# A change to a kernel

A Trainium2 kernel in raw Bass. Each change is traced through the code before it is run; then its result is given, and at the end why.

## The inputs

The reference program's inputs, by name, type and shape:

~~~text
x: float32 [64, 128, 256]
ctx_1024: float32 [64, 128, 256]
mask_Bx1xSxS2_ik1: int32 [64, 1, 128, 128]
L0_attn_Wq: float32 [256, 1024]
L0_attn_Wk: float32 [256, 1024]
L0_attn_Wv: float32 [256, 1024]
L0_attn_Wo: float32 [1024, 256]
L0_attn_rel_bias: float32 [32, 16]
L0_attn_h_bias: float32 [32, 16]
L0_attn_v_bias: float32 [32, 16]
L0_xattn_w_q: float32 [256, 256]
L0_xattn_w_k: float32 [256, 256]
L0_xattn_w_v: float32 [256, 256]
L0_xattn_w_o: float32 [256, 256]
L0_ffn_Ws: float32 [256, 8]
L0_ffn_bs: float32 [8]
L0_ffn_W1: float32 [8, 256, 1024]
L0_ffn_b1: float32 [8, 1024]
L0_ffn_W2: float32 [8, 1024, 256]
L0_ffn_b2: float32 [8, 256]
L1_attn_W_qkv: float32 [256, 768]
L1_attn_b_qkv: float32 [768]
L1_attn_W_proj: float32 [256, 256]
L1_attn_b_proj: float32 [256]
L1_xattn_W_out: float32 [256, 256]
L1_xattn_b_out: float32 [256]
L1_ffn_gate_w: float32 [16, 256]
L1_ffn_w_gate: float32 [16, 256, 128]
L1_ffn_w_up: float32 [16, 256, 128]
L1_ffn_w_down: float32 [16, 128, 256]
L1_ffn_sw_gate: float32 [256, 128]
L1_ffn_sw_up: float32 [256, 128]
L1_ffn_sw_down: float32 [128, 256]
~~~

## The kernel

This version passes the check below. Parts that the changes do not touch are left out, as marked.

~~~python
from contextlib import ExitStack
import concourse.bass as bass
from concourse import mybir
from concourse.alu_op_type import AluOpType as ALU
ACT = mybir.ActivationFunctionType
AX = mybir.AxisListType
F32 = mybir.dt.float32
BF16 = mybir.dt.bfloat16
I32 = mybir.dt.int32
U32 = mybir.dt.uint32
P = 128
NB = 64
D = 256
DC = D // P
UNITS = NB // 2
HEADS = 16
GH = 8
# ... lines 18 to 20 left out
class Steps:
# ... lines 22 to 27 left out
    def count(self, kind, ahead=0, scale=1):
        base = scale * (self.n.get(kind, 0) + ahead)
        if self.i is None:
            return base
        return self.i * (scale * self.per.get(kind, 0)) + base
    def half(self, kind, which):
        base = (self.n.get(kind, 0) + 1 - which) // 2
        if self.i is None:
            return base
        return self.i * (self.per.get(kind, 0) // 2) + base
# ... lines 38 to 58 left out
class Semaphores:
# ... lines 60 to 63 left out
    def __call__(self, n):
        self.made.append(self.nc.alloc_semaphore(name=f"{self.tag}_{n}"))
# ... lines 66 to 70 left out
class Phase:
# ... lines 72 to 74 left out
    def sb(self, n, shape, dt=F32):
        return self.ctx.enter_context(self.nc.sbuf_tensor(f"{self.tag}_{n}", shape, dt))
    def pb(self, n, shape=(P, 512), dt=F32):
        return self.ctx.enter_context(self.nc.psum_tensor(f"{self.tag}_{n}", list(shape), dt))
    def sem(self, n):
        return self.semaphores(n)
def wait(eng, sem, value):
    if isinstance(value, int) and value <= 0:
        return
    eng.wait_ge(sem, value)
def token_rows(t, first, n):
    return t[bass.ds(first, n), :, :].rearrange("b p c -> p b c")
def attention_phase(nc, tag, kind, x_in, x_out, ctx_in, mask_in, ident, w, bias, qmask):
    own = kind == "self"
    HD = 64 if own else 16
# ... lines 90 to 155 stand in the diff
        if s[0] in MISC:
            k.append("MISC")
        k += ["LINK"] * {"LN1": 2, "V": 1}.get(s[0], 0)
        return k
# ... lines 160 to 167 stand in the diff
            return ctx.enter_context(nc.sbuf_tensor(f"{tag}_{n}", shape, dt))
        def pb(n):
            return ctx.enter_context(nc.psum_tensor(f"{tag}_{n}", [P, 512], F32))
        xs = [sb(f"xs{u}", [P, 2, D]) for u in range(2)]
        xres = [sb(f"xres{b}", [P, D]) for b in range(2)]
# ... lines 173 to 184 left out
        else:
# ... lines 186 to 188 left out
            vv = [sb(f"v{u}", [P, 2, D]) for u in range(2)] if kind == "project" else cs
            maskraw = sb("maskraw", [P, 2, P], I32)
            maskadd = [sb(f"maskadd{u}", [P, 2, P]) for u in range(2)]
        if kind == "project":
# ... lines 193 to 199 stand in the diff
        oT = sb("oT", [P, OC, P])
        s_ps = [[pb(f"s{g}{j}") for j in range(2)] for g in range(2)]
        t_ps = [pb(f"t{j}") for j in range(npt)]
        m_ps = [pb(f"m{j}") for j in range(nmisc)]
# ... lines 204 to 207 left out
        s_xres = [sem(f"xres_loaded{b}") for b in range(2)]
        s_out = [sem(f"x_stored{b}") for b in range(2)]
        s_scores = sem("scores_made")
        s_less = sem("score_heads_biased")
        s_exp = sem("prob_heads_made")
        s_pt = sem("prob_halves_transposed")
        s_ptc = sem("prob_halves_copied")
        s_pv = sem("group_outputs_made")
        s_on = sem("group_outputs_normed")
        s_mfull = [sem(f"misc{j}_full") for j in range(nmisc)]
        s_mfree = [sem(f"misc{j}_free") for j in range(nmisc)]
# ... lines 219 to 231 left out
        def misc_made(wk, back=1):
            n = wk.n["MISC"] - back
            m = n % nmisc
            if nmisc == 1:
                return 0, wk.count("MISC", 1 - back)
            base = n // 2 + 1
            return m, base if wk.i is None else wk.i * (wk.per["MISC"] // 2) + base
        def kj(h):
            return (h // 2, h % 2) if own else (h % 4, h // 4)
        with nc.Block() as block:
            @block.sync
            def _(sp):
                def emit(wk, s):
                    if s[0] == "LN1":
                        u = s[1]
                        wait(sp, s_ln, wk.count("LN1", -1))
                        sp.dma_start(xs[u][:, :, :], token_rows(x_in, wk.count("LN1", scale=2), 2)).then_inc(s_x[u], 16)
                        if not own:
                            wait(sp, s_mkd, wk.count("LN1"))
# ... lines 251 to 257 stand in the diff
            @block.gpsimd
            def _(pool):
                nc.gpsimd.memset(power[:, :], -0.5).then_inc(s_pow, 1)
                pool.wait_ge(s_pow, 1)
# ... lines 262 to 279 stand in the diff
                        m, n = misc_made(wk)
# ... lines 281 to 301 stand in the diff
                        wait(pe, s_less, wk.count("S", -1, GH))
                        for kk in range(4):
                            for j in range(2):
                                rows = slice(64 * j, 64 * j + 64)
                                cols = slice(P * b, P * b + P)
                                if own:
# ... lines 308 to 313 left out
                    elif k == "T":
                        g, half = s[2], s[3]
                        wait(pe, s_exp, wk.count("T", 1, 4))
                        wait(pe, s_ptc, wk.count("T", 1 - npt))
# ... lines 318 to 320 left out
                    elif k == "V":
                        u, g = s[1], s[2]
                        wait(pe, s_ptc, wk.count("T"))
                        wait(pe, s_on, wk.count("V"))
# ... lines 325 to 329 left out
                        mm.then_inc(s_pv, 1)
                    elif k == "LNT":
                        m = begin(wk)
                        wait(pe, s_ln, wk.count("LNT", 1))
# ... lines 334 to 337 left out
                    elif k == "CT":
                        m = begin(wk)
                        u = s[1]
                        wait(pe, s_c[u], 16 * (wk.half("CT", u) + 1))
                        for c in range(DC):
                            for b in range(2):
                                mm = nc.tensor.transpose(m_ps[m][:, D * c + P * b:D * c + P * b + P], cs[u][:, b, P * c:P * c + P], ident)
# ... lines 345 to 353 stand in the diff
                                wt = lambda c: w["qkv"][:, c, P * ch:P * ch + P]
                            else:
                                wt = lambda c: w[k][:, c, P * c2:P * c2 + P]
                            src = cT if k == "KP" else xnT
                            for c in range(DC):
                                mm = nc.tensor.matmul(m_ps[m][:, D * c2:D * c2 + D], wt(c), src[:, c, :],
                                                      start=(c == 0), stop=(c == DC - 1))
                        mm.then_inc(s_mfull[m], 1)
                    elif k == "VP":
# ... lines 363 to 369 left out
                        else:
                            for b in range(2):
                                for c in range(DC):
                                    mm = nc.tensor.matmul(m_ps[m][:, D * b:D * b + D], cT[:, c, P * b:P * b + P], w["VP"][:, c, :],
                                                          start=(c == 0), stop=(c == DC - 1))
# ... lines 375 to 393 stand in the diff
                        mm.then_inc(s_mfull[m], 1)
                    ran(wk, s)
                run_units(pe, emit, kinds, pre, first, body, turns, last, post)
            def full(wk, eng, s):
                m, used = misc(wk)
                eng.wait_ge(s_mfull[m], used + 1)
                return m
            @block.scalar
            def _(act):
# ... lines 403 to 413 stand in the diff
                        nc.scalar.activation(probT[half][:, :, :].rearrange("p h q -> p (h q)"), t_ps[half % npt][:, :], ACT.Copy).then_inc(s_ptc, 1)
                    elif k == "LNT" and kind != "plain":
                        m = full(wk, act, s)
                        nc.scalar.activation(xnT[:, :, :].rearrange("p c t -> p (c t)"), m_ps[m][:, :], ACT.Copy).then_inc(s_mfree[m], 1)
                    elif k == "CT":
                        m = full(wk, act, s)
                        dst = cT if kind == "project" else kT[s[1]]
                        nc.scalar.activation(dst[:, :, :].rearrange("p c t -> p (c t)"), m_ps[m][:, :], ACT.Copy).then_inc(s_mfree[m], 1)
                    elif k == "VP" and own:
                        m = full(wk, act, s)
                        b, j = s[2] // 2, s[2] % 2
                        nc.scalar.activation(vv[s[1]][:, b, 512 * j:512 * j + 512], m_ps[m][:, :], ACT.Copy).then_inc(s_mfree[m], 1)
                    elif k == "OT":
                        m = full(wk, act, s)
                        c0, n = (4 * s[2], 4) if own else (0, 2)
                        nc.scalar.activation(oT[:, c0:c0 + n, :].rearrange("p c t -> p (c t)"), m_ps[m][:, 0:P * n], ACT.Copy).then_inc(s_mfree[m], 1)
# ... lines 430 to 432 left out
            def _(dve):
# ... lines 434 to 436 left out
                def link(wk, ins, nth):
                    ins.then_inc(s_chain, 1)
                    hold(s_chain, wk.count("LINK", nth))
                def emit(wk, s):
                    k = s[0]
                    if k == "S":
                        u, g = s[1], s[2]
                        hold(s_scores, wk.count("S", 1))
                        for h in range(GH):
# ... lines 446 to 450 left out
                            nc.vector.tensor_tensor_reduce(out=prob[g % 2][:, h, :], in0=s_ps[g % 2][j][:, P * kk:P * kk + P], in1=add,
                                                           scale=-scale, scalar=BIG, op0=ALU.add, op1=ALU.min,
                                                           accum_out=nmax[g % 2][:, h:h + 1]).then_inc(s_less, 1)
# ... lines 454 to 474 left out
                    elif k == "QK":
                        m = full(wk, dve, s)
                        t, ch = divmod(2 * s[2], 8)
                        dst = (qT, kT)[t][s[1]]
                        nc.vector.tensor_copy(dst[:, ch:ch + 2, :].rearrange("p c t -> p (c t)"), m_ps[m][:, :]).then_inc(s_mfree[m], 1)
                    elif k == "QP" or k == "LNT" and kind == "plain":
# ... lines 481 to 484 left out
                        ins.then_inc(s_mfree[m], 1)
                    elif k == "KP":
                        m = full(wk, dve, s)
                        nc.vector.tensor_copy(kT[s[1]][:, :, :].rearrange("p c t -> p (c t)"), m_ps[m][:, :]).then_inc(s_mfree[m], 1)
                    elif k == "VP" and not own:
                        m = full(wk, dve, s)
                        nc.vector.tensor_copy(vv[s[1]][:, :, :].rearrange("p c t -> p (c t)"), m_ps[m][:, :]).then_inc(s_mfree[m], 1)
                    elif k == "V":
# ... lines 493 to 499 stand in the diff
                        inv = rinv[g % 2][:, :].unsqueeze(2).to_broadcast([P, GH, HD])
                        nc.vector.tensor_tensor(dst, src, inv, ALU.mult).then_inc(s_on, 1)
                    elif k == "WO":
                        m = full(wk, dve, s)
                        b = s[1]
                        if kind == "plain":
                            wait(dve, s_xb[b], wk.half("WO", b) + 1)
                        else:
                            wait(dve, s_xres[b], 16 * (wk.half("WO", b) + 1))
                        wait(dve, s_out[b], 16 * wk.half("WO", b))
                        nc.vector.tensor_tensor(xout[b][:, :], m_ps[m][:, 0:D], xres[b][:, :], ALU.add).then_inc(s_mfree[m], 1)
                    ran(wk, s)
                run_units(dve, emit, kinds, pre, first, body, turns, last, post)
def bias_phase(nc, onehot_in, tables_in, bias):
    KB = 8
    ROWS = 32
    NT = ROWS * len(tables_in)
    W3 = 3 * HEADS
    with ExitStack() as ctx:
        onehot = ctx.enter_context(nc.sbuf_tensor("bias_onehot", [NT, P, P], BF16))
# ... lines 520 to 525 left out
        made = ctx.enter_context(nc.semaphore("bias_made"))
# ... lines 527 to 529 left out
            def _(sp):
                for t, src in enumerate(tables_in):
                    sp.dma_start(table[ROWS * t:ROWS * t + ROWS, :], src).then_inc(loaded, 16)
                sp.dma_start(onehot[:, :, :], onehot_in).then_inc(loaded, 16)
# ... lines 534 to 550 left out
            def _(pe):
                pe.wait_ge(split, 5)
                for b in range(P // KB):
                    if b >= 2:
                        pe.wait_ge(summed, b - 1)
                    for k in range(KB):
                        mm = nc.tensor.matmul(ps[b % 2][:, W3 * k:W3 * k + W3], onehot[:, KB * b + k, :],
                                              parts[:, :, :].rearrange("p n h -> p (n h)"), start=True, stop=True)
                    mm.then_inc(made, 1)
def linear_phase(nc, x_in, x_out, ident, w_in, b_in, const):
    NX = 4
    HC = 8
    with ExitStack() as ctx:
        ph = Phase(nc, ctx, "linear")
        sb, pb, sem = ph.sb, ph.pb, ph.sem
# ... lines 566 to 604 left out
        def unit(t, nxt):
            u, j = t % 2, t % NX
            norm, (lnt, q, k0, k1) = prepare(t + 1)
            if not nxt:
                return [("KV0", u), ("KV1", u), ("AT0", u, j), ("AT1", u, j)]
            return norm + [("KV0", u), lnt, ("KV1", u), q, ("AT0", u, j), k0, ("AT1", u, j), k1]
        pre = sum(prepare(0), [])
        first = sum((unit(t, True) for t in range(NX)), [])
        body = first
        turns = UNITS // NX - 2
        last = sum((unit(t, t < NX - 1) for t in range(NX)), [])
# ... lines 616 to 623 left out
        with nc.Block() as block:
# ... lines 625 to 631 left out
                def emit(wk, s):
                    if s[0] == "LN1":
                        wait(sp, s_sum, wk.count("LN1", 1 - NX, 2))
                        sp.dma_start(xs[s[1]][:, :, :], token_rows(x_in, wk.count("LN1", scale=2), 2)).then_inc(s_x[s[1]], 16)
                    ran(wk, s)
# ... lines 637 to 641 left out
                def emit(wk, s):
                    if s[0] == "LN1":
                        pool.wait_ge(s_var, wk.count("LN1", 1))
                        nc.gpsimd.tensor_tensor(rstd[:, :], var[:, :], power[:, :], ALU.pow).then_inc(s_rstd, 1)
                    if s[0] in ("AT0", "AT1"):
                        b = int(s[0][2])
                        pool.wait_ge(s_sum, wk.count(s[0], 1, 2) - 1 + b)
                        pool.sem_inc(s_fence, 1)
                        pool.dma_start(token_rows(x_out, wk.count(s[0], 0, 2) + b, 1).rearrange("p b c -> p (b c)"),
                                       xo[b][:, :]).then_inc(s_out[b], 16)
                    ran(wk, s)
# ... lines 653 to 713 left out
            def _(dve):
# ... lines 715 to 722 left out
                def link(wk, ins, nth):
                    ins.then_inc(s_chain, 1)
                    hold(s_chain, wk.count("LINK", nth))
                def emit(wk, s):
# ... lines 727 to 772 left out
                    elif k in ("AT0", "AT1"):
# ... lines 774 to 778 left out
                        ins = nc.vector.tensor_tensor(att[b][:, :].rearrange("p (c h d) -> p c h d", c=DC, h=HC),
# ... lines 780 to 787 left out
def route_phase(nc, x_in, xn_out, ident, ws_in, bs_in, const, prob, index, value, n_exp, cap):
    Q = 4
    NU = NB // Q
    E = n_exp
# ... lines 792 to 795 left out
    with ExitStack() as ctx:
        ph = Phase(nc, ctx, "route")
        sb, pb, sem = ph.sb, ph.pb, ph.sem
# ... lines 799 to 824 left out
        def unit(u, nxt):
            return ([("LN1", 1 - u)] if nxt else []) + [("LN2", u), ("T", u), ("L", u)]
        pre, first = [("LN1", 0)], unit(0, True) + unit(1, True)
        body = first
        turns, last = NU // 2 - 2, unit(0, True) + unit(1, False)
# ... lines 830 to 842 left out
                def emit(wk, s):
                    k = s[0]
                    if k == "LN1":
                        u = s[1]
                        wait(sp, s_ln, wk.count(k, -1))
                        sp.dma_start(xs[u][:, :, :], token_rows(x_in, wk.count(k, 0, Q), Q)).then_inc(s_x[u], 16)
                    ran(wk, s)
# ... lines 850 to 855 left out
                def emit(wk, s):
                    k = s[0]
                    if k == "LN1":
                        pool.wait_ge(s_var, wk.count(k, 1))
                        nc.gpsimd.tensor_tensor(rstd[s[1]][:, :], var[:, :], power[:, :], ALU.pow).then_inc(s_rstd, 1)
                    if k == "LN2":
                        u = s[1]
                        pool.wait_ge(s_ln, wk.count(k, 1))
                        pool.sem_inc(s_fence, 1)
                        pool.dma_start(token_rows(xn_out, wk.count(k, 0, Q), Q), xn[u][:, :, :]).then_inc(s_st[u], 16)
                    ran(wk, s)
# ... lines 867 to 893 left out
            def _(act):
                def emit(wk, s):
                    k = s[0]
                    if k == "T":
                        for c in range(DC):
                            act.wait_ge(s_t, wk.count(k, 0, 2) + (c + 1))
                            nc.scalar.activation(xnT[:, c, :, :].rearrange("p b t -> p (b t)"), tps[c][:, :], ACT.Copy).then_inc(s_tc, 1)
                    ran(wk, s)
                run_units(act, emit, kinds, pre, first, body, turns, last, [])
# ... lines 903 to 905 left out
                def link(wk, ins, nth):
                    ins.then_inc(s_chain, 1)
                    dve.wait_ge(s_chain, wk.count("LINK", nth))
                    dve.sem_inc(s_fence, 1)
# ... lines 910 to 955 left out
        before = sb("before", [P, E, NB])
# ... lines 957 to 959 left out
        slot = sb("slot", [P, E, NB], I32)
# ... lines 961 to 980 left out
        with nc.Block() as block:
            @block.scalar
            def _(act):
                act.wait_ge(s_exl, 1)
                nc.scalar.activation(ex[:, :, :], less[:, :, :], ACT.Exp).then_inc(s_exd, 1)
# ... lines 986 to 1012 left out
            def _(dve):
# ... lines 1014 to 1077 left out
                for n in range(3):
                    ins = nc.vector.tensor_tensor(rhs[:, :, :, 2 + n, :], hot, pparts[n][:, :, :].unsqueeze(3).to_broadcast([P, NB, E, HI]), ALU.mult)
# ... lines 1080 to 1094 left out
def expert_phase(nc, x_rows, xn_rows, ident, w1_in, b1_in, w2_in, b2_in, index, value, n_exp, cap, F):
    E, FC = n_exp, F // P
    NH = cap // P
    TC = NH // 2
    with ExitStack() as ctx:
        ph = Phase(nc, ctx, "expert")
        sb, pb, sem = ph.sb, ph.pb, ph.sem
# ... lines 1102 to 1124 left out
        def tile(t, prev, nxt_tile, nxt_expert):
            u, half = (t // 2) % 2, t % 2
# ... lines 1127 to 1138 left out
        pre = [("GATHER", 0), ("LDW", 0), ("GT", 0, 0)]
        first = sum((tile(t, t > 0, True, True) for t in range(4)), [])
        body = sum((tile(t, True, True, True) for t in range(4)), [])
        turns = (2 * E - 8) // 4
        last = sum((tile(t, True, t < 3, t < 2) for t in range(4)), [])
        post = [("Y", 1, 1, k) for k in range(TC)]
        def kinds(s):
            return [s[0]]
        with nc.Block() as block:
            @block.sync
            def _(sp):
                def emit(wk, s):
                    if s[0] == "LDW":
                        u = s[1]
                        wait(sp, s_yb, wk.count("Y"))
                        e = wk.count("LDW")
                        sp.dma_start(w1[u][:, :, :], w1_in[bass.ds(e, 1), :, :].rearrange("a (c p) f -> p (a c) f", p=P)).then_inc(s_w[u], 16)
                        sp.dma_start(w2[u][:, :, :], w2_in[bass.ds(e, 1), :, :].rearrange("a (c p) f -> p (a c) f", p=P)).then_inc(s_w[u], 16)
                        sp.dma_start(b2[u][:, :], b2_in[bass.ds(e, 1), :].to_broadcast([P, D])).then_inc(s_w[u], 16)
                        sp.dma_start(b1[u][:, :], b1_in[bass.ds(e, 1), :, :].rearrange("a p f -> p (a f)")).then_inc(s_w[u], 16)
                    wk.done(s[0])
                run_units(sp, emit, kinds, pre, first, body, turns, last, post)
            @block.gpsimd
            def _(pool):
# ... lines 1163 to 1169 left out
                def emit(wk, s):
# ... lines 1171 to 1180 left out
                    elif k == "Y":
                        u, half, j = s[1:]
# ... lines 1183 to 1194 left out
            def _(pe):
                def emit(wk, s):
                    k = s[0]
                    if k == "GT":
                        u, half = s[1:]
# ... lines 1200 to 1206 left out
                    elif k == "H":
                        u, half, f = s[1:]
# ... lines 1209 to 1217 left out
                    elif k == "Y":
                        u, half, j = s[1:]
# ... lines 1220 to 1236 left out
            def _(act):
                def emit(wk, s):
# ... lines 1239 to 1243 left out
                    elif k == "H":
                        u, half, f = s[1:]
                        act.wait_ge(s_h, wk.count(k, 1))
                        nc.scalar.activation(hT[half][:, f, :], hps[f % 4][:, 0:TC * P], ACT.Gelu_apprx_tanh,
                                             bias=b1[u][:, f:f + 1]).then_inc(s_hc, 1)
# ... lines 1249 to 1251 left out
            def _(dve):
                def emit(wk, s):
# ... lines 1254 to 1256 left out
                    elif k == "Y":
                        u, half, j = s[1:]
# ... lines 1259 to 1269 left out
    E = a["L1_ffn_w_gate"].shape[0]
    with nc.Block() as block:
        @block.sync
        def _(sp):
            for t, routed, shared in ((wg, "L1_ffn_w_gate", "L1_ffn_sw_gate"), (wu, "L1_ffn_w_up", "L1_ffn_sw_up")):
                for c in range(DC):
                    sp.dma_start(t[:, c, 0:E, :], a[routed][:, P * c:P * c + P, :].rearrange("e p h -> p e h")).then_inc(loaded, 16)
                    sp.dma_start(t[:, c, E, :], a[shared][P * c:P * c + P, :]).then_inc(loaded, 16)
            sp.dma_start(wd[:, 0:E, :], a["L1_ffn_w_down"].rearrange("e h d -> h e d")).then_inc(loaded, 16)
            sp.dma_start(wd[:, E, :], a["L1_ffn_sw_down"]).then_inc(loaded, 16)
    return 16 * 10
def moe_phase(nc, x_in, x_out, ident, gate_in, wg, wu, wd, w_loaded, w_count, n_exp):
    E, Q = n_exp, 4
    X = E + 1
    NT = NB // Q
    TOP = 8
    TINY = 1e-12
    with ExitStack() as ctx:
        ph = Phase(nc, ctx, "moe")
        sb, pb, sem = ph.sb, ph.pb, ph.sem
# ... lines 1290 to 1338 left out
        def tile(u, prev, nxt):
            s = []
            for e in range(X):
                s.append(("GU", u, e))
                if e > 0:
                    s.append(("DN", u, e - 1))
                elif prev:
                    s.append(("DN", 1 - u, X - 1))
                if nxt:
# ... lines 1348 to 1356 stand in the diff
        parity = lambda u, e: (u + e) % 2
        def kinds(s):
            return [s[0]] + ["LINK"] * LINKS.get(s[0], 0)
        def ran(wk, s):
            for k in kinds(s):
                wk.done(k)
        with nc.Block() as block:
            @block.sync
            def _(sp):
                sp.dma_start(gate[:, :], gate_in).then_inc(s_gw, 16)
                def emit(wk, s):
                    if s[0] == "LN1":
                        u = s[1]
                        wait(sp, s_acc, wk.count("DN", -(X + 1)))
                        sp.dma_start(xs[u][:, :, :], token_rows(x_in, wk.count("LN1", 0, Q), Q)).then_inc(s_x[u], 16)
                    ran(wk, s)
                run_units(sp, emit, kinds, pre, first, body, turns, last, post)
# ... lines 1374 to 1470 left out
            def _(dve):
# ... lines 1472 to 1482 left out
                def link(wk, ins, nth):
                    ins.then_inc(s_chain, 1)
                    hold(s_chain, wk.count("LINK", nth))
                def emit(wk, s):
# ... lines 1487 to 1529 left out
                    elif k == "DN":
# ... lines 1531 to 1536 left out
                        if e < X - 1:
                            base = xs[u] if e == 0 else acc[u]
                            for b in range(Q):
                                ins = nc.vector.scalar_tensor_tensor(acc[u][:, b, :], dps[b // 2][:, D * (b % 2):D * (b % 2) + D],
                                                                     comb[u][:, b, e:e + 1], base[:, b, :], ALU.mult, ALU.add)
                        else:
                            for j in range(2):
                                ins = nc.vector.tensor_tensor(acc[u][:, 2 * j:2 * j + 2, :].rearrange("p b d -> p (b d)"), dps[j][:, :],
                                                              acc[u][:, 2 * j:2 * j + 2, :].rearrange("p b d -> p (b d)"), ALU.add)
                        ins.then_inc(s_acc, 1)
                    ran(wk, s)
                    if k == "DN" and s[2] == 0:
                        wk.done("ZERO")
# ... lines 1550 to 1571 stand in the diff
            return c.enter_context(nc.sbuf_tensor(n, shape, dt))
        ident = sb("ident", [P, P])
        qmask = sb("qmask", [P, 4])
        w_sem = ctx.enter_context(nc.semaphore("consts_loaded"))
        with ExitStack() as inner:
            qkv = sb("wqkv", [P, DC, 3072], c=inner)
            wo = sb("wo", [P, 8, D], c=inner)
            bias = sb("bias", [P, HEADS, P], c=inner)
            with nc.Block() as block:
                @block.sync
                def _(sp):
                    sp.dma_start(ident[:, :], a["eye"]).then_inc(w_sem, 16)
                    sp.dma_start(qmask[:, :], a["head_rows"]).then_inc(w_sem, 16)
                    for n, name in enumerate(("L0_attn_Wq", "L0_attn_Wk", "L0_attn_Wv")):
                        sp.dma_start(qkv[:, :, 1024 * n:1024 * n + 1024], a[name].rearrange("(c p) n -> p c n", p=P)).then_inc(w_sem, 16)
# ... lines 1587 to 1595 stand in the diff
            for k in ("QP", "KP", "VP", "o"):
                xw[k] = sb(f"xw_{k}", [P, DC, D], c=inner)
            with nc.Block() as block:
                @block.sync
                def _(sp):
# ... lines 1601 to 1609 stand in the diff
        rows = lambda t: t.rearrange("b p d -> (b p) d")
        with ExitStack() as inner:
            prob = sb("prob", [P, NB, E0], c=inner)
            index = sb("index", [P, E0, CAP // P], U32, c=inner)
            value = sb("value", [P, E0, CAP // P], c=inner)
            route_phase(nc, x2, xn3, ident[:, :], a["L0_ffn_Ws"], a["L0_ffn_bs"], a, prob, index, value, E0, CAP)
# ... lines 1616 to 1627 stand in the diff
            pw = {"o": sb("pw_o", [P, DC, D], c=inner), "bout": sb("pw_bout", [P, D], c=inner)}
            with nc.Block() as block:
                @block.sync
                def _(sp):
# ... lines 1632 to 1647 stand in the diff
    rp = np.abs(rel)
    f = np.maximum(rp, 1).astype(np.float32)
    large = exact + (np.log(f / np.float32(exact)) / np.float32(np.log(far / exact)) * np.float32(nb - exact)).astype(np.int32)
# ... lines 1651 to 1657 stand in the diff
    ids = [buckets(k - q), buckets(q % 32 - k % 32), buckets(q // per - k // per)]
    onehot = np.zeros((96, P, P), np.float32)
    for t, b in enumerate(ids):
        for r in range(32):
            onehot[32 * t + r] = (b == r).T
# ... lines 1663 to 1674 stand in the diff
    import concourse.bacc as bacc
    from concourse.bass_utils import run_bass_kernel_spmd
    nc = bacc.Bacc("TRN2", target_bir_lowering=False, num_devices=1)
    arrays = {k: np.ascontiguousarray(v) for k, v in inputs.items()}
    for k in ("L1_attn_W_proj", "L1_attn_b_proj"):
        arrays.pop(k)
    for k in "qkvo":
        arrays[f"xw_{k}T"] = np.ascontiguousarray(arrays.pop(f"L0_xattn_w_{k}").T)
    arrays["xw_out"] = np.ascontiguousarray(arrays.pop("L1_xattn_W_out").T)
    b1 = arrays.pop("L0_ffn_b1")
    arrays["ffn_b1"] = np.ascontiguousarray(b1.reshape(b1.shape[0], -1, P).transpose(0, 2, 1))
# ... lines 1686 to 1691 stand in the diff
~~~

## The check

Each version is built for the chip and then run in the instruction-level simulator with its race detector on. The run must end, and the outputs must be finite and agree with the reference within bounds. A version can fail by a data race, a semaphore race, a deadlock, NaN or inf, wrong values, a read of memory that it has not written, or a refusal by the build. The simulator fills memory that was never written with NaN and refuses most reads of bytes that still belong to an earlier tile.

## Change 1, to the kernel above

~~~diff
--- before.py
+++ after.py
@@ -90,66 +90,62 @@
     CW = GH * HD // P
     OC = HEADS * HD // P
     scale = 1.0 if own else (0.25 if kind == "project" else 1.0 / 16.0)
-    npt, nmisc = (1, 2) if own else (2, 1)
+    npt, nmisc = 1, 2
     def unit(u, prev, nxt):
         o = 1 - u
-        pv = (o, 3)
-        mid = lambda g: (u, g)
-        f = {}
+        steps = []
         if own:
-            f[0] = [[], [], [], [("LNT", o), ("QK", o, 0), ("QK", o, 1)]]
-            f[1] = [[("QK", o, 2)], [("QK", o, 3)], [], [("QK", o, 4)]]
-            f[2] = [[("QK", o, 5)], [("QK", o, 6)], [("QK", o, 7)], [("VP", o, 0)]]
-            f[3] = [[("VP", o, 1)], [("VP", o, 2)], [("VP", o, 3)], []]
+            f = [[[("VP", u, 0), ("VP", u, 1)], [("VP", u, 2)], [("VP", u, 3)]],
+                 [[("LNT", o)], [("QK", o, 0)], [("QK", o, 1), ("QK", o, 2)]],
+                 [[("QK", o, 3)], [("QK", o, 4)], [("QK", o, 5)]],
+                 [[("QK", o, 6), ("QK", o, 7)], [], []]]
         elif kind == "project":
-            f[0] = [[], [], [], [("LNT", o)]]
-            f[1] = [[], [], [], [("QP", o)]]
-            f[2] = [[("CT", o)], [], [], [("KP", o)]]
-            f[3] = [[], [("VP", o, 0)], [], []]
+            f = [[[("VP", u, 0)], [], []], [[("LNT", o)], [], [("QP", o)]],
+                 [[], [("CT", o)], []], [[("KP", o)], [], []]]
         else:
-            f[0] = [[], [], [], [("LNT", o)]]
-            f[1] = [[], [], [], []]
-            f[2] = [[("CT", o)], [], [], []]
-            f[3] = [[], [], [], []]
-        steps = [("UNIT", u)]
+            f = [[[], [], []], [[("LNT", o)], [], []], [[], [("CT", o)], []], [[], [], []]]
+        if not nxt:
+            f = [[[s for s in part if s[0] == "VP"] for part in slot] for slot in f]
         for g in range(4):
-            p = pv if g == 0 else mid(g - 1)
-            fill = f[g] if nxt else [[], [], [], []]
-            live = prev or g > 0
-            steps.append(("S", u, g))
-            steps += fill[0]
+            before, before2 = ((u, g - 1) if g else (o, 3)), ((u, g - 2) if g > 1 else (o, 2 + g))
+            live, live2 = prev or g > 0, prev or g > 1
+            steps.append(("E", u, g, 0))
+            if live2:
+                steps.append(("V", *before2))
+            if live:
+                steps.append(("T", *before, 0))
             if g == 0 and nxt:
                 steps.append(("LN1", o))
-            ob = {1: (o, 1), 3: (u, 0)}.get(g)
-            if g == 1 and not prev:
-                ob = None
-            if ob and own:
-                steps.append(("OT", ob[1], 0))
+                if kind == "project":
+                    steps.append(("LDC", o))
+            b = before2[1] // 2
+            ended = live2 and before2[1] % 2 == 1
+            steps += f[g][0]
+            if ended:
+                steps.append(("OT", b, 0))
+            steps.append(("E", u, g, 1))
             if live:
-                steps.append(("T", *p, 0))
-            if ob:
-                steps.append(("OT", ob[1], 1 if own else 0))
-            steps += fill[1]
-            if live:
-                steps.append(("T", *p, 1))
-            steps.append(("E", u, g))
-            steps += fill[2]
-            if ob:
-                steps.append(("WO", ob[1]))
-            if live:
-                steps.append(("V", *p))
+                steps.append(("T", *before, 1))
+            if ended and own:
+                steps.append(("OT", b, 1))
+            steps += f[g][1]
             if g == 0 and nxt:
                 steps.append(("LN2", o))
-            steps += fill[3]
-            if g == 1 and nxt:
+            if g < 3:
+                steps.append(("S", u, g + 1))
+            elif nxt:
+                steps += [("UNIT", o), ("S", o, 0)]
+            if g == 1 and nxt and kind == "plain":
                 steps.append(("LDC", o))
+            steps += f[g][2]
+            if ended:
+                steps.append(("WO", b, nxt or g < 2))
         return steps
-    pre = {"self": [("LN1", 0), ("LN2", 0), ("LNT", 0)] + [("QK", 0, c) for c in range(8)]
-           + [("VP", 0, j) for j in range(4)],
-           "project": [("LDC", 0), ("LN1", 0), ("LN2", 0), ("LNT", 0), ("CT", 0), ("QP", 0), ("KP", 0), ("VP", 0, 0)],
-           "plain": [("LDC", 0), ("LN1", 0), ("LN2", 0), ("LNT", 0), ("CT", 0)]}[kind]
-    post = [("T", 1, 3, 0), ("T", 1, 3, 1), ("V", 1, 3)]
-    post += [("OT", 1, 0)] + ([("OT", 1, 1)] if own else []) + [("WO", 1)]
+    pre = {"self": [("LN1", 0), ("LN2", 0), ("LNT", 0)] + [("QK", 0, c) for c in range(8)],
+           "project": [("LDC", 0), ("LN1", 0), ("LN2", 0), ("LNT", 0), ("QP", 0), ("CT", 0), ("KP", 0)],
+           "plain": [("LDC", 0), ("LN1", 0), ("LN2", 0), ("LNT", 0), ("CT", 0)]}[kind] + [("UNIT", 0), ("S", 0, 0)]
+    post = [("V", 1, 2), ("T", 1, 3, 0), ("T", 1, 3, 1), ("V", 1, 3)]
+    post += [("OT", 1, 0)] + ([("OT", 1, 1)] if own else []) + [("WO", 1, False)]
     MISC = ("LNT", "CT", "QK", "QP", "KP", "VP", "OT", "WO")
     def kinds(s):
         k = [s[0]]
@@ -160,8 +156,9 @@
     def ran(wk, s):
         for k in kinds(s):
             wk.done(k)
-    first, body, last = unit(0, False, True), unit(1, True, True) + unit(0, True, True), unit(1, True, False)
-    turns = (UNITS - 2) // 2
+    body = unit(1, True, True) + unit(0, True, True)
+    first, last = unit(0, False, True) + body, unit(1, True, False)
+    turns = (UNITS - 4) // 2
     with ExitStack() as ctx:
         sem = ctx.enter_context(Semaphores(nc, tag))
         def sb(n, shape, dt=F32):
@@ -193,7 +190,7 @@
             cT = sb("cT", [P, DC, 2 * P])
         prob = [sb(f"prob{g}", [P, GH, P]) for g in range(2)]
         nmax = [sb(f"nmax{g}", [P, GH]) for g in range(2)]
-        rsum = [sb(f"rsum{g}", [P, GH]) for g in range(2)]
+        rsum = [sb(f"rsum{g}", [P, GH]) for g in range(4)]
         rinv = [sb(f"rinv{g}", [P, GH]) for g in range(2)]
         probT = [sb(f"probT{j}", [P, 4, P]) for j in range(2)]
         osb = [sb(f"o{b}", [P, HEADS, HD]) for b in range(2)]
@@ -251,7 +248,7 @@
                             sp.dma_start(maskraw[:, :, :], token_rows(mask_in, wk.count("LN1", scale=2), 2)).then_inc(s_mk, 16)
                     if s[0] == "LDC" and not own:
                         u = s[1]
-                        wait(sp, s_pv, wk.count("V", -1))
+                        wait(sp, s_pv, wk.count("V"))
                         sp.dma_start(cs[u][:, :, :], token_rows(ctx_in, wk.count("LDC", scale=2), 2)).then_inc(s_c[u], 16)
                     ran(wk, s)
                 run_units(sp, emit, kinds, pre, first, body, turns, last, post)
@@ -262,18 +259,18 @@
                 def hold(sem_, value):
                     wait(pool, sem_, value)
                     pool.sem_inc(s_fence, 1)
-                def emit(wk, s):
-                    if s[0] == "S" and s[2] in (0, 2):
-                        b = s[2] // 2
-                        pool.dma_start(xres[b][:, :], token_rows(x_in, wk.count("UNIT", -1, 2) + b, 1)
-                                       .rearrange("p b c -> p (b c)")).then_inc(s_xres[b], 16)
+                def load_xres(b, seq):
+                    pool.dma_start(xres[b][:, :], token_rows(x_in, seq, 1).rearrange("p b c -> p (b c)")).then_inc(s_xres[b], 16)
+                for b in range(2):
+                    load_xres(b, b)
+                def emit(wk, s):
                     ran(wk, s)
                     if s[0] == "LN1":
                         wait(pool, s_var, wk.count("LN1"))
                         nc.gpsimd.tensor_tensor(rstd[:, :], var[:, :], power[:, :], ALU.pow).then_inc(s_rstd, 1)
-                    if s[0] == "E" and s[2] in (0, 2) and kind == "plain":
+                    if s[0] == "V" and s[2] in (0, 2) and kind == "plain":
                         b = s[2] // 2
-                        wait(pool, s_xres[b], 16 * wk.count("UNIT"))
+                        wait(pool, s_xres[b], 16 * (wk.half("WO", b) + 1))
                         nc.gpsimd.tensor_tensor(xres[b][:, :], xres[b][:, :], w["bout"][:, :], ALU.add).then_inc(s_xb[b], 1)
                     if s[0] == "WO":
                         b = s[1]
@@ -281,21 +278,28 @@
                         hold(s_mfree[m], n)
                         pool.dma_start(token_rows(x_out, wk.count("WO", -1), 1).rearrange("p b c -> p (b c)"),
                                        xout[b][:, :]).then_inc(s_out[b], 16)
+                        if s[2]:
+                            load_xres(b, wk.count("WO", 1))
                 run_units(pool, emit, kinds, pre, first, body, turns, last, post)
                 for b in range(2):
                     pool.wait_ge(s_out[b], 16 * UNITS)
             @block.tensor
             def _(pe):
-                ot_steps = {}
+                made_at = {}
+                def wait_made(wk, *names):
+                    for name in names:
+                        mb, n = misc_made(wk, wk.n["MISC"] - made_at[name])
+                        wait(pe, s_mfree[mb], n)
                 def begin(wk):
                     m, used = misc(wk)
                     wait(pe, s_mfree[m], used)
                     return m
                 def emit(wk, s):
                     k = s[0]
+                    if k in MISC:
+                        made_at[(k, s[2]) if k == "OT" else k] = wk.n.get("MISC", 0)
                     if k == "UNIT":
-                        for m in range(nmisc):
-                            wait(pe, s_mfree[m], wk.count("MISC") if nmisc == 1 else wk.half("MISC", m))
+                        wait_made(wk, *{"self": ("QK",), "project": ("QP", "KP"), "plain": ("LNT", "CT")}[kind])
                     elif k == "S":
                         u, g = s[1], s[2]
                         b = g // 2
@@ -345,9 +349,8 @@
                         mm.then_inc(s_mfull[m], 1)
                     elif k in ("QK", "QP", "KP"):
                         m = begin(wk)
-                        if k == "QK" and s[2] == 0 or k != "QK":
-                            mb, n = misc_made(wk)
-                            wait(pe, s_mfree[mb], n)
+                        if k != "QK" or s[2] == 0:
+                            wait_made(wk, "CT" if k == "KP" else "LNT")
                         for c2 in range(2):
                             if own:
                                 ch = 2 * s[2] + c2
@@ -375,19 +378,17 @@
                         mm.then_inc(s_mfull[m], 1)
                     elif k == "OT":
                         m = begin(wk)
-                        b, half = s[1], s[2]
+                        half = s[2]
+                        b = s[1]
                         wait(pe, s_on, wk.count("V"))
                         flat = osb[b][:, :, :].rearrange("p h d -> p (h d)")
                         for c in range(4 if own else 2):
                             cc = 4 * half + c
                             mm = nc.tensor.transpose(m_ps[m][:, P * c:P * c + P], flat[:, P * cc:P * cc + P], ident)
                         mm.then_inc(s_mfull[m], 1)
-                        ot_steps[half] = wk.n.get("MISC", 0)
                     elif k == "WO":
                         m = begin(wk)
-                        for at in ot_steps.values():
-                            mb, n = misc_made(wk, wk.n["MISC"] - at)
-                            wait(pe, s_mfree[mb], n)
+                        wait_made(wk, *[("OT", half) for half in range(2 if own else 1)])
                         for c in range(OC):
                             mm = nc.tensor.matmul(m_ps[m][:, 0:D], oT[:, c, :], w["o"][:, c, :],
                                                   start=(c == 0), stop=(c == OC - 1))
@@ -403,11 +404,12 @@
                 def emit(wk, s):
                     k = s[0]
                     if k == "E":
-                        g = s[2]
-                        for h in range(GH):
-                            wait(act, s_less, wk.count("E", 0, GH) + (h + 1))
+                        g, half = s[2:]
+                        for h4 in range(4):
+                            h = 4 * half + h4
+                            wait(act, s_less, wk.count("E", 0, 4) + (h4 + 1))
                             nc.scalar.activation(prob[g % 2][:, h, :], prob[g % 2][:, h, :], ACT.Exp, scale=-1.0,
-                                                 bias=nmax[g % 2][:, h:h + 1], accum_out=rsum[g % 2][:, h:h + 1]).then_inc(s_exp, 1)
+                                                 bias=nmax[g % 2][:, h:h + 1], accum_out=rsum[g][:, h:h + 1]).then_inc(s_exp, 1)
                     elif k == "T":
                         half = s[3]
                         wait(act, s_pt, wk.count("T", 1))
@@ -493,7 +495,7 @@
                         g = s[2]
                         b = g // 2
                         wait(dve, s_exp, wk.count("V", 1, GH))
-                        link(wk, nc.vector.reciprocal(rinv[g % 2][:, :], rsum[g % 2][:, :]), 1)
+                        link(wk, nc.vector.reciprocal(rinv[g % 2][:, :], rsum[g][:, :]), 1)
                         wait(dve, s_pv, wk.count("V", 1))
                         dst = osb[b][:, GH * (g % 2):GH * (g % 2) + GH, :]
                         src = o_ps[:, 0:GH * HD].rearrange("p (h d) -> p h d", d=HD)
@@ -1348,9 +1350,9 @@
                     s += {2: [("LN1", 1 - u)], 3: [("LN2", 1 - u)], 4: [("XT", 1 - u)], 6: [("RT", 1 - u)]}.get(e, [])
             return s
         pre = [("LN1", 0), ("LN2", 0), ("XT", 0), ("RT", 0)]
-        first = tile(0, False, True)
         body = tile(1, True, True) + tile(0, True, True)
-        turns = (NT - 2) // 2
+        first = tile(0, False, True) + body
+        turns = (NT - 4) // 2
         last = tile(1, True, False)
         post = [("DN", 1, X - 1)]
         LINKS = {"LN1": 2, "RT": 9}
@@ -1550,22 +1552,13 @@
                 def out_before(wk, u):
                     return wk.half("ZERO", u)
                 run_units(dve, emit, lambda s: kinds(s) + ["ZERO"] * (s[0] == "DN" and s[2] == 0), pre, first, body, turns, last, post)
-STAGE = 9
-def build(nc, a, stage=9):
+def build(nc, a):
     def scratch(name, shape, dt=F32):
         return nc.dram_tensor(name, shape, dt).ap()
     x1 = scratch("x_after_attn0", (NB, P, D))
     x2 = scratch("x_after_xattn0", (NB, P, D))
     x4 = scratch("x_after_linear", (NB, P, D))
     x5 = scratch("x_after_xattn1", (NB, P, D))
-    def copy_out(nc, src, dst):
-        with nc.semaphore("copied") as s, nc.Block() as block:
-            @block.sync
-            def _(sp):
-                sp.dma_start(dst, src).then_inc(s, 16)
-                sp.wait_ge(s, 16)
-    outs = {1: x1, 2: x2, 4: x4, 5: x5}
-    outs[stage] = a["out"]
     mask = a["mask_Bx1xSxS2_ik1"].rearrange("b o q k -> (b o) q k")
     with ExitStack() as ctx:
         def sb(n, shape, dt=F32, c=ctx):
@@ -1587,9 +1580,7 @@
                     sp.dma_start(wo[:, :, :], a["L0_attn_Wo"].rearrange("(c p) n -> p c n", p=P)).then_inc(w_sem, 16)
                     sp.wait_ge(w_sem, 96)
             bias_phase(nc, a["bucket_onehot"], [a["L0_attn_rel_bias"], a["L0_attn_h_bias"], a["L0_attn_v_bias"]], bias)
-            attention_phase(nc, "attn0", "self", a["x"], outs[1], None, None, ident[:, :], {"qkv": qkv, "o": wo}, bias, None)
-        if stage == 1:
-            return
+            attention_phase(nc, "attn0", "self", a["x"], x1, None, None, ident[:, :], {"qkv": qkv, "o": wo}, bias, None)
         xw = {}
         with ExitStack() as inner:
             ws = ctx.enter_context(nc.semaphore("xattn0_weights"))
@@ -1601,9 +1592,7 @@
                     for k, name in (("QP", "xw_qT"), ("KP", "xw_kT"), ("VP", "xw_vT"), ("o", "xw_oT")):
                         sp.dma_start(xw[k][:, :, :], a[name].rearrange("(c p) n -> p c n", p=P)).then_inc(ws, 16)
                     sp.wait_ge(ws, 64)
-            attention_phase(nc, "xattn0", "project", outs[1], outs[2], a["ctx_1024"], mask, ident[:, :], xw, None, qmask[:, :])
-        if stage == 2:
-            return
+            attention_phase(nc, "xattn0", "project", x1, x2, a["ctx_1024"], mask, ident[:, :], xw, None, qmask[:, :])
         E0, F0 = a["L0_ffn_Ws"].shape[1], a["L0_ffn_W1"].shape[2]
         CAP = NB * P // E0
         xn3 = scratch("x_normed_for_experts", (NB, P, D))
@@ -1616,12 +1605,7 @@
             expert_phase(nc, rows(x2), rows(xn3), ident[:, :], a["L0_ffn_W1"], a["ffn_b1"], a["L0_ffn_W2"], a["L0_ffn_b2"],
                          index, value, E0, CAP, F0)
         x3 = x2
-        if stage == 3:
-            copy_out(nc, x2, a["out"])
-            return
-        linear_phase(nc, x3, outs[4], ident[:, :], a["L1_attn_W_qkv"], a["L1_attn_b_qkv"], a["head_blocks"])
-        if stage == 4:
-            return
+        linear_phase(nc, x3, x4, ident[:, :], a["L1_attn_W_qkv"], a["L1_attn_b_qkv"], a["head_blocks"])
         E1 = a["L1_ffn_w_gate"].shape[0]
         with ExitStack() as inner:
             ws = ctx.enter_context(nc.semaphore("xattn1_weights"))
@@ -1632,16 +1616,14 @@
                     sp.dma_start(pw["o"][:, :, :], a["xw_out"].rearrange("(c p) n -> p c n", p=P)).then_inc(ws, 16)
                     sp.dma_start(pw["bout"][:, :], a["L1_xattn_b_out"].rearrange("(a n) -> a n", a=1).to_broadcast([P, D])).then_inc(ws, 16)
                     sp.wait_ge(ws, 32)
-            attention_phase(nc, "xattn1", "plain", outs[4], outs[5], a["ctx_1024"], mask, ident[:, :], pw, None, qmask[:, :])
-        if stage == 5:
-            return
+            attention_phase(nc, "xattn1", "plain", x4, x5, a["ctx_1024"], mask, ident[:, :], pw, None, qmask[:, :])
         with ExitStack() as inner:
             wg = sb("wg", [P, DC, E1 + 1, P], c=inner)
             wu = sb("wu", [P, DC, E1 + 1, P], c=inner)
             wd = sb("wd", [P, E1 + 1, D], c=inner)
             moe_sem = ctx.enter_context(nc.semaphore("moe_weights_loaded"))
             n = load_moe_weights(nc, a, wg, wu, wd, moe_sem)
-            moe_phase(nc, outs[5], a["out"], ident[:, :], a["L1_ffn_gate_w"], wg, wu, wd, moe_sem, n, E1)
+            moe_phase(nc, x5, a["out"], ident[:, :], a["L1_ffn_gate_w"], wg, wu, wd, moe_sem, n, E1)
 def buckets(rel):
     import numpy as np
     nb, exact, far = 16, 8, 128
@@ -1651,7 +1633,7 @@
     return (rel > 0).astype(np.int32) * nb + np.where(rp < exact, rp, np.minimum(large, nb - 1))
 def constants():
     import numpy as np
-    import ml_dtypes
+    bf16 = mybir.dt.np(BF16)
     pos = np.arange(P)
     q, k = pos[:, None], pos[None, :]
     per = P // 32
@@ -1663,12 +1645,12 @@
     rows = (pos % 64) // 16
     head = pos // 16
     blocks = np.concatenate([head[:, None] == head[None, :], head[:, None] == np.arange(8)[None, :]], 1)
-    bf = lambda t: np.ascontiguousarray(t).astype(ml_dtypes.bfloat16)
+    bf = lambda t: np.ascontiguousarray(t).astype(bf16)
     each = lambda row: np.broadcast_to(row, (P, len(row)))
     route = {"lower": bf(pos[:, None] < pos[None, :]), "iota1": bf(each(pos + 1)), "iotahi": bf(each(np.arange(8))),
              "seqno": bf(each(np.arange(NB))), "pcol": pos[:, None].astype(np.float32),
              "chain_mask": np.ascontiguousarray(np.broadcast_to(np.arange(NB) > 0, (P, 8, NB))).astype(np.float32)}
-    return {**route, "head_blocks": blocks.astype(np.float32), "eye": np.eye(P, dtype=np.float32), "bucket_onehot": onehot.astype(ml_dtypes.bfloat16),
+    return {**route, "head_blocks": blocks.astype(np.float32), "eye": np.eye(P, dtype=np.float32), "bucket_onehot": onehot.astype(bf16),
             "head_rows": (rows[:, None] == np.arange(4)[None, :]).astype(np.float32)}
 def kernel(**inputs):
     import numpy as np
@@ -1686,6 +1668,6 @@
     arrays.update(constants())
     a = {k: nc.dram_tensor(k, v.shape, mybir.dt.from_np(v.dtype), kind="ExternalInput").ap() for k, v in arrays.items()}
     a["out"] = nc.dram_tensor("out", (NB, P, D), F32, kind="ExternalOutput").ap()
-    build(nc, a, STAGE)
+    build(nc, a)
     r = run_bass_kernel_spmd(nc, [arrays], core_ids=[0])
     return r.results[0]["out"]
~~~

### Trace

1. The hunks in order.
   - Bank counts: `npt, nmisc = 1, 2` for all kinds. `unit` is rewritten: E in halves, V two groups late, S one group early, VP moved into its own unit, WO gains a flag. New `pre` and `post`.
   - `first` takes in one body, and `turns` shrinks.
   - `rsum` goes from 2 to 4 tiles.
   - The LDC wait on `s_pv` changes.
   - Pool: `xres` is loaded up front and after each WO whose flag is set, and the `xb` add moves to V.
   - PE: `made_at`/`wait_made` replace `ot_steps` and the all-bank UNIT wait.
   - ACT: E runs by halves, into `rsum[g]`. DVE: reciprocal of `rsum[g]`.
   - moe: `first`/`turns`. Stage code removed. bf16 numpy type taken from `mybir.dt.np`.

2. Banks: `s_ps` 4 + `t_ps` 1 + `m_ps` 2 + `o_ps` leaves 8 if `o_ps` is one bank. The old sum was also 4+3+1. It closes. SBUF grows by 2 tiles of 32 B per partition, which is nothing.

3. Trip counts. Attention: UNITS=32; first holds units 0,1,2 (parities 0,1,0), turns = 14 gives 28 units starting at parity 1, last is one unit of parity 1. 3+28+1=32. MoE: NT=16; 3+12+1=16. Body MISC counts come from two equal units, so `per["MISC"] // 2` is exact: project 9 per unit, 18 per body; plain 6 and 12; self 1+8+4+4+2=19 and 38.

4. Group order. In slot g the steps are E(g,0), V(g-2), T(g-1,0), E(g,1), T(g-1,1), S(g+1). For V, PE waits `s_ptc` at `wk.count("T")`. At slot 2 of unit 0, T has run for group 0 only (2 halves), so the wait is 2. Does the T(g-1,0) copy overwrite `probT[0]` while V(g-2) reads it? ACT waits `s_pt` for the T transpose, which PE issues after V, and the Trainium skill's TensorE page says matmuls start and complete in program order. Closed. With npt=1, T waits `wk.count("T", 0)`: every earlier copy out of the one bank.

5. E halves: `wk.count("E", 0, 4) + (h4 + 1)`. For group n, half 0 has E count 2n, so the values are 8n+1..8n+4; half 1 gives 8n+5..8n+8. S raises `s_less` by 8. T half k waits for 4(k+1) exps. They match.

6. Is the two-deep `prob` still safe? S(g+1) overwrites group g-1, whose T halves stand earlier in the slot. The DVE wait is `hold(s_scores, wk.count("S", 1))`, and PE raises `s_scores` for S(g+1) after those T halves. The T count at S number n is 2(n-1) in both the old and the new order, and the S count is n in both, so a wait formed from either is unmoved. PE's `s_less` wait of 8(n-1) covers the score bank from two groups back.

7. `rsum[g]`: E(u,g) writes it; DVE V(u,g) reads it two slots later, after `s_exp` reaches 8(n+1). The next unit's E(g) overwrites it only after `s_less` from S(next,g), which stands after that V on DVE; the reciprocal was also held by `link`. Two tiles would have clashed with E(g+2,0); four do not.

8. UNIT now waits only for named evacuations. Self: QK 7 alone. What of QK 6 on the other bank? Its data is K chunks 4 to 5, used by odd groups; S(u,1) comes after VP 0, whose `begin` waits for the free count of the MISC two earlier, which is QK 6. QK 0, 1, 4, 5 were passed by earlier `begin` calls. Project waits QP and KP; plain waits LNT and CT. All are made in the same unit as their UNIT, so no difference crosses the loop boundary. The same holds for KP←CT, QK/QP←LNT and WO←OT. `made_at` is the index before the step, and `misc_made` gives index//2+1, the right count.

9. VP is no longer covered by UNIT. Does V(u,0) in slot 2 read `vv[u]` before it is copied? Project: VP has index k. In the first unit LNT is k+1 and QP k+2, whose `begin` waits for bank k. With prev, LNT k+1 and OT k+2. In the last unit OT k+1 and WO k+2. All stand before slot 2. Self: VP 3 is followed by LNT and QK 0, or by OT 0 and OT 1 in the last unit; the second waits for it. Plain has no VP, and CT waited `s_c`. Closed in all three.

10. `xnT` and `cT`: VP(u) reads them in slot 0. LNT(o) in slot 1 and CT(o) in slot 2 are evacuated only after `s_mfull`, which PE raises after the VP matmuls. VP follows QK or KP on PE, which had waited for LNT or CT. The order holds.

11. LDC. Plain: `cs[o]` doubles as V. LDC sits in slot 1 after V(o,3), and `wk.count("V")` includes it, so the last reader is done. The old `-1` would have fallen one short here. Project: LDC in slot 0 waits through V(o,2); the last reader of `cs[o]` was CT(o) in the previous unit, earlier on PE than that V. CT's `half` values: counts 0,1,2 give 16,16,32 on alternate semaphores. Correct.

12. `xres`: rows 0 and 1 are loaded first. After WO number j (count n=j+1) the load takes row `count("WO", 1)`=j+2, the same buffer's next row. Unit 31: slot 1 stores 61 and loads 63 (`g < 2`); slot 3 stores 62 with flag False; post stores 63, False. Every row is loaded once and none is past 63. The reload follows `hold(s_mfree[m], n)`, raised by the DVE add that read `xres[b]`.

13. Plain bias add at V: at V(N,0) the WO count is 2N, half(0)=N, wait 16(N+1). At V(N,2), count 2N+1, half(1)=N, the same. In post, count 63 gives 31, wait 512, the 32nd load. DVE's `s_xb` wait is half+1. The pool load of `xres[1]` for unit N is issued in slot 1 of unit N, before V(N,2) in the next slot 0. Fine.

14. `osb[b]` and `oT`: V(next,2b) on DVE waits for `s_pv`, made after OT on PE. OT waits for `s_on` of all V so far, both groups of b. The next OT copy waits for `s_mfull`, made after WO. The OT copies that WO reads are covered by `wait_made`.

15. Deadlock: each printed wait names an earlier step of the common order, or an earlier engine's part of the same step. SP's LDC names earlier V; pool's WO hold names DVE's part of the same WO; LN1's pool part precedes LN2 on DVE. No backward edge found. Could LN2(o) overwrite the normed tile that LNT reads? The wait is left out, but DVE evacuates QK or QP (or LNT itself) before the next LN2.

16. Semaphore race: `s_mfree[m]` is raised by both ACT and DVE, in all kinds. Each reuse of a bank first waits for the previous free count on PE, so the increments are ordered. `s_xres[b]` gets its next load only after its consumer, so no two loads are in flight on it.

17. Host side: `mybir.dt.np(BF16)` stands as the inverse of the used `from_np`; its existence is not shown. `STAGE` has no remaining use in the printed code, and `build(nc, a)` matches its new signature.

18. Weighing: no fault was found. The riskiest new access is PE's V reading `vv[u]` after the UNIT wait was narrowed; `wait(pe, s_mfree[m], used)` in `begin` of the second later MISC closes it. What remains is the dtype helper. The forecast is a pass.

Verdict before the run: it passes the check (chance of passing: 83 in 100).

### Result

The version passed the check.

## Why change 1 passed

A near version deadlocked:

~~~text
DeadlockException: Deadlock detected!
simulate(): machine quiescent with 5 timeline(s) still parked — deadlock:
  The program has branches, so an instruction said to be still to come may never run.
  Core 0: DVE is stuck at I-3481 (EventSemaphore, just before kernel.py:512): attn0_xres_loaded1 (Sem111) is 496 and must be >= 512. Everything found on this core that adds to it has run; PL I-422 (DMACopy, kernel.py:263) is the last in program order.
[cut]
~~~

From that version to this one (the hunks that bear on the fault; 10 others are left out):

~~~diff
--- before.py
+++ after.py
@@ -130,15 +130,15 @@
                 steps.append(("OT", b, 1))
             steps += f[g][1]
+            if g == 0 and nxt:
+                steps.append(("LN2", o))
             if g < 3:
                 steps.append(("S", u, g + 1))
             elif nxt:
                 steps += [("UNIT", o), ("S", o, 0)]
-            if g == 0 and nxt:
-                steps.append(("LN2", o))
             if g == 1 and nxt and kind == "plain":
                 steps.append(("LDC", o))
             steps += f[g][2]
             if ended:
-                steps.append(("WO", b, nxt))
+                steps.append(("WO", b, nxt or g < 2))
         return steps
     pre = {"self": [("LN1", 0), ("LN2", 0), ("LNT", 0)] + [("QK", 0, c) for c in range(8)],
~~~

The easiest place to break was the last reload of `xres[1]`. The change takes that load off the step `("S", u, g)` and ties it to the flag on WO: `if s[2]: load_xres(b, wk.count("WO", 1))`. WO for `b` = 1 runs in slot 1 of the following unit, so unit 31's slot 1 stores row 61 and must fetch row 63, which the WO in `post` consumes.

The near version wrote `("WO", b, nxt)`. Unit 31 has `nxt` False, so only units 1 to 30 reload: 1 + 30 = 31 loads, 31 × 16 = 496. DVE's last `wait(dve, s_xres[b], 16 * (wk.half("WO", b) + 1))` asks for 16 × (31 + 1) = 512. The message gives exactly these two values for `attn0_xres_loaded1`, and PL I-422, a DMACopy, as the last addition.

With `nxt or g < 2`, unit 31's slot 1 also reloads, making 32 loads and 512. Slot 3 stays unflagged there, so `xres[0]` has 1 + 31 = 32 loads and no row past 63 is asked for.

The deciding rule comes from the code and the message: a wait ends only if the program holds enough increments. The old kernel loaded both buffers in every unit, keyed to S, so no flag was needed.

On a chip. No chip run of this version is shown, and a pass in the simulator leaves that open.

The trace in hindsight. The forecast was right. Step 12 decided it: slot 1 of unit 31 "stores 61 and loads 63", giving 32 loads.

Step 8 is false in "the MISC two earlier, which is QK 6": that holds only for unit 0. Later, OT 0, OT 1 and WO stand between QK 7 and VP 0, and OT 0's `begin` waits for QK 6.

Step 9 is false in "VP 3 is followed by LNT and QK 0" wherever `prev` and `nxt` are both true: OT 0 follows LNT.

Step 11 is false in "CT(o) in the previous unit": the last reader of `cs[o]` ran two units back.

All three conclusions survive. The LN2 wait (step 15) rested on left-out lines; the pass settles this and the dtype helper for the simulator.

To carry over. When a buffer's reload moves from the start of a unit to the end of the step that consumes it, count the loads per buffer through the last unit and `post`. A flag that means "another unit follows" misses a consumer that runs one unit late.
